# A change to a kernel

A Trainium2 kernel in raw Bass. Each change is traced through the code before it is run; then its result is given, and at the end why.

## The inputs

From the reference program:

~~~python
kernel_name = 'mk_early_fusion_d2_tok_img768_r4_3fa488'
~~~

The reference program's inputs, by name, type and shape:

~~~text
x: float32 [16, 1, 224, 224]
txt: float32 [16, 128, 192]
L0_tok_W: float32 [192, 256]
L0_attn_W_A: float32 [192, 12]
L0_attn_W_V: float32 [192, 192]
L0_attn_W_proj: float32 [192, 192]
L0_attn_b_proj: float32 [192]
L0_ffn_in_weight: float32 [768, 192]
L0_ffn_in_bias: float32 [768]
L0_ffn_out_weight: float32 [768, 192]
L1_attn_sc_token: float32 [1, 196, 192]
L1_attn_W_qkv: float32 [192, 576]
L1_attn_W_proj: float32 [192, 192]
L1_attn_b_proj: float32 [192]
L1_ffn_w_router: float32 [4, 192]
L1_ffn_gamma1: float32 [192]
L1_ffn_beta1: float32 [192]
L1_ffn_w1: float32 [1344, 192]
L1_ffn_b1: float32 [1344]
L1_ffn_w2: float32 [384, 960]
L1_ffn_b2: float32 [384]
~~~

## The kernel

This version passes the check below. Parts that the changes do not touch are left out, as marked.

~~~python
import numpy as np
import concourse.bass as bass
from concourse import mybir
from contextlib import ExitStack
B = 16
IMG, TXT, SC = 196, 128, 196
N = IMG + TXT
C = 192
P, T = 108, 3
KC = 96
KP = 128
H, D = 12, 16
NK1 = N + SC
TK1, KT1 = 104, 5
TK2, KT2 = P, T
FH = 768
FT = FH // 128
E, CAP = 4, N // 2
PAD = 8 * ((CAP + 7) // 8) - CAP
ROUNDS = (CAP + PAD) // 8
NF = N // 2 + 1
FW = 82
SCALE = float(D) ** -0.5
Q_PARTS = (0, 0, 0, 1, 1, 2)
K_PARTS = (0, 1, 2, 0, 1, 0)
GROUPS = 3
class Ring:
    def __init__(self, name, banks, fillings, signal, first):
        self.banks, self.uses, self.start, self.size = banks, [], {}, {}
        for step, uses in fillings:
            self.start[step], self.size[step] = len(self.uses), len(uses)
            self.uses += uses
        self.full = signal(name + "_full", len(self.uses), first=first)
        self.free = {e: signal(f"{name}_free_{e}", self.uses.count(e), first=first) for e in sorted(set(self.uses))}
    def skip(self, eng, who, i, step):
        if step not in self.start:
            return
        u, n = self.start[step], self.size[step]
        if who == "pe":
# ... lines 40 to 45 left out
            eng.sem_inc(self.full.sem, n)
        elif self.uses[u:u + n].count(who):
            s = self.free[who]
            eng.wait_ge(s.sem, s.at(i, self.uses[:u].count(who)))
            eng.sem_inc(s.sem, self.uses[u:u + n].count(who))
    def order(self, u):
        return self.uses[:u + 1].count(self.uses[u])
    def filled(self, eng, i, u):
        eng.wait_ge(self.full.sem, self.full.at(i, u + 1))
    def emptied(self, eng, i, u):
        s = self.free[self.uses[u]]
        eng.wait_ge(s.sem, s.at(i, self.order(u)))
    def bank(self, eng, i, u):
        if u >= 2:
            self.emptied(eng, i, u - 2)
        else:
            p = len(self.uses) - 1
            while p % 2 != u % 2:
                p -= 1
            self.emptied(eng, i - 1, p)
        return self.banks[:, u % 2, :]
    def at(self, u):
        return self.banks[:, u % 2, :]
class Signal:
    def __init__(self, sem, per, primed=1, first=0):
        self.sem, self.per, self.primed, self.first = sem, per, primed, first
    def at(self, i, n):
        return (i + self.primed) * self.per + n
def build(nc, A):
    fp32, bf16, i32 = mybir.dt.float32, mybir.dt.bfloat16, mybir.dt.int32
    ALU, ACT, AX = mybir.AluOpType, mybir.ActivationFunctionType, mybir.AxisListType
    ctx = ExitStack()
    with ctx:
        def sb(name, shape, dt=fp32):
            return ctx.enter_context(nc.sbuf_tensor(name, shape, dt))
        primed = []
        def signal(name, per=1, prime=1, first=0):
            s = Signal(ctx.enter_context(nc.semaphore(name)), per, prime - first, first)
            if per and prime:
                primed.append(s)
            return s
# ... lines 87 to 105 left out
        identb = sb("identb", [128, 128], bf16)
        dft = sb("dft", [KP, T, 2, 2, FW])
        idft = sb("idft", [KP, 2, 2, N])
        rc = sb("rc", [KP, N])
# ... lines 110 to 137 left out
        rest = sb("rest", [KC, 4, N])
        qpack = sb("qpack", [KP, H, N], bf16)
        kpack = sb("kpack", [KP, H, NK1], bf16)
        v1 = sb("v1", [KP, KT1, H, 32])
        v2 = sb("v2", [KP, KT2, H, 32])
        mxh = sb("mxh", [P, 4, T, 2])
        mx = sb("mx", [P, T, 4])
        mr = sb("mr", [P, T, 4])
        mp = sb("mp", [P, T, 3, 4], bf16)
        mT = sb("mT", [12, N], bf16)
        NP = 12
        prob = sb("prob", [128, NP, N])
        av = sb("av", [128, GROUPS, N])
        ha = sb("ha", [P, T, C])
        hc = sb("hc", [P, T, C])
        hab = sb("hab", [P, T, C])
        xna = sb("xna", [P, T, C])
        xn5 = sb("xn5", [P, T, C])
        xTa = sb("xTa", [KC, 2, N])
        lg = sb("lg", [P, T, E])
        lmx = sb("lmx", [P, T])
        nta = sb("nta", [P, T])
        pr = sb("pr", [P, T, E])
        prT = sb("prT", [E, N])
        hx = sb("hx", [P, T, C])
        yA = sb("yA", [KP, 2, N])
        pall = sb("pall", [B * E, N])
        work = sb("work", [B * E, N + PAD])
        top8 = sb("top8", [B * E, 8])
        selall = sb("selall", [B * E, N])
        gateall = sb("gateall", [B * E, N])
        sel = sb("sel", [KP, N])
        gate = sb("gate", [KP, N])
        yT = sb("yT", [KP, 2, N])
        gm = sb("gm", [P, T, C])
        acc = sb("acc", [P, T, C])
        hxb = sb("hxb", [P, T, C])
        fin = sb("fin", [P, T, C])
        lin = ctx.enter_context(nc.psum_tensor("lin", [128, 2, 512], fp32))
        mps = ctx.enter_context(nc.psum_tensor("mps", [128, 2, 512], fp32))
        sps = ctx.enter_context(nc.psum_tensor("sps", [128, 3, 512], fp32))
        aps = ctx.enter_context(nc.psum_tensor("aps", [128, 512], fp32))
        def dram(name, shape, dt=fp32):
            return nc.dram_tensor(name, shape, dt, kind="Internal").ap()
        scr = dram("scr", (2, 3, C, N), bf16)
        hx_d = dram("hx_d", (B, P, T, C))
        y_d = dram("y_d", (B, KP, 2, N))
        pr_d = dram("pr_d", (B * E, N))
        sel_d = dram("sel_d", (B, E, N))
        gate_d = dram("gate_d", (B, E, N))
        TAIL = {0: ["den"], 1: ["norm"], 3: ["proj4"], 4: ["t4"], 5: ["log"], 6: ["exp", "ln5"], 7: ["prob"],
                8: ["prt", "t5"]}
        LATE = {0: ["hidden"], 1: ["out"], 2: ["t3"], 5: ["qk"], "end": ["values"]}
        EARLY = {3: ["tok"], 6: ["t1"], 7: ["zv"], 8: ["zt"], 9: ["dft"], 12: ["inv"], 13: ["proj"], "end": ["t2"]}
        TAIL2 = {0: ["den"], 1: ["norm", "gate"], 2: ["final"]}
        MOE = {0: ["count"], 1: ["qk"], 4: ["hidden"], "end": ["values"]}
        OUT = {3: ["out"]}
        d, a = ["dve"], ["act"]
        BANKS = {"tok": a, "t1": a * 2, "zv": d + a * 2, "zt": d, "dft": d * 2, "inv": a * 2, "proj": d * 2, "t2": a * 2,
                 "hidden": a * 6, "out": d * 2, "t3": a * 2, "qk": d * 4, "values": a * 2,
                 "den": d, "norm": d * GROUPS, "proj4": d * 2, "t4": a * 2, "log": d, "prt": d, "t5": a * 2,
                 "gate": a * 2, "final": d * 2, "count": d * 2}
        def fillings(slots, streams, att=None):
            found = []
            for slot in slots:
                w = att.maxima(slot) if att else None
                if w:
                    found.append((("max", slot), d * len(w[1])))
                for stream in streams:
                    found += [(step, BANKS[step]) for step in stream.get(slot, ()) if step in BANKS]
                if w and w[2]:
                    found.append((("row", slot), a))
            return found
        class Attention:
            def __init__(self, name, kt, rows, halves, values, streams, first):
                self.kt, self.rows, self.halves, self.values = kt, rows, halves, values
                self.width = N if halves == 1 else NK1 // 2
                self.mu = 4 * T * halves
                self.units = H * kt
                self.slots = list(range(GROUPS * kt)) + ["end"]
                self.ring = Ring(name + "_mps", mps, fillings(self.slots, streams, self), signal, first)
                self.scored = signal(name + "_scored", self.units)
                self.exped = signal(name + "_exped", self.units)
                self.summed = signal(name + "_summed", self.units)
                self.copied = signal(name + "_copied", GROUPS)
                self.maxed = signal(name + "_maxed", GROUPS)
                self.rows_in = signal(name + "_rows_in", 48 * GROUPS)
                self.first = signal(name + "_first", 4)
                self.third = signal(name + "_third", 4)
                self.second = signal(name + "_second", 4)
                self.scr_in = signal(name + "_scr_in", 64)
                self.pack_in = [signal(f"{name}_pack_in{q}", 192) for q in range(GROUPS)]
            def maxima(self, slot):
                if slot == "end":
                    return None
                q, k = divmod(slot, self.kt)
                parts = self.kt - 1
                if k == parts:
                    return None
                size = self.mu // parts
                return (q + 1) % GROUPS, range(k * size, (k + 1) * size), k == parts - 1
            def batch(self, i, q):
                if q:
                    return i if has(i, 0, B - 1) else None
                return i + 1 if has(i, -1, B - 2) else None
        def has(i, lo, hi):
            return not isinstance(i, int) or lo <= i <= hi
        one = Attention("own_shared", KT1, TK1, 2, v1, [TAIL], -2)
        two = Attention("own", KT2, TK2, 1, v2, [TAIL2], -1)
        back, last = one.ring, two.ring
        front = Ring("front", lin, fillings(one.slots, [LATE, EARLY]), signal, -2)
        moe = Ring("moe", lin, fillings(two.slots, [OUT, MOE]), signal, -1)
        F, R, M, O = front.start, back.start, moe.start, last.start
        def streams_of(i, second):
            if second:
                return [(TAIL2, last, i - 1, has(i, 1, B)), (OUT, moe, i, has(i, 0, B - 1)),
                        (MOE, moe, i + 1, has(i, -1, B - 2))]
            return [(TAIL, back, i - 1, has(i, 1, B)), (LATE, front, i + 1, has(i, -1, B - 2)),
                    (EARLY, front, i + 2, has(i, -2, B - 3))]
        def iteration(eng, who, i, second, quad, maxima, rows, step):
            att = two if second else one
            for slot in att.slots:
                if has(i, 0, B - 1):
                    quad(att, i, slot)
                w = att.maxima(slot)
# ... lines 263 to 277 left out
        def loops(eng, run, second):
            for i in range(-1 if second else -2, 1):
                run(i)
            with eng.Fori(1, B - 1 if second else B - 2) as i:
                run(i)
            for i in range(B - 1 if second else B - 2, B + 1):
                run(i)
# ... lines 285 to 312 left out
        SETUP_POOL, SETUP_DVE = 11, 13
        block = ctx.enter_context(nc.Block())
        LOADS = [
            (w_tok, A["w_tok"]), (w_a, A["w_a"]), (w_v0, A["w_v0"]), (w_p0, A["w_p0"]),
            (w_in, A["w_in"]), (b_in, A["b_in"]), (w_out, A["w_out"]), (w_qkv, A["w_qkv"]),
            (w_r, A["w_r"]), (gamma, A["gamma"]), (beta, A["beta"]), (w_1, A["w_1"]),
            (w_2, A["w_2"]), (ident, A["ident"]), (dft, A["dft"]), (idft, A["idft"]),
            (spread, A["spread"]), (gather, A["gather"]), (emask, A["emask2"]), (emaskc, A["emask"])]
        NLOAD = len(LOADS) + 3 * H + 3 + 1
        def tiles2(bank):
            return bank.rearrange("p (t c) -> p t c", t=2)[:, :, 0:C]
        @block.sync
        def _(sp):
# ... lines 326 to 332 left out
                sp.dma_start(w_p1[r:r + D, hd // 4, :], A["w_p1"][hd * D:(hd + 1) * D, :]).then_inc(loads.sem, 16)
                for s in range(2):
                    sp.dma_start(w_2a[r:r + D, s, hd // 4, :],
                                 A["w_2a"][s, hd * D:(hd + 1) * D, :]).then_inc(loads.sem, 16)
            sp.dma_start(b_p0[:, :], A["b_p0"].partition_broadcast(P)).then_inc(loads.sem, 16)
            sp.dma_start(b_p1[:, :], A["b_p1"].partition_broadcast(P)).then_inc(loads.sem, 16)
            sp.dma_start(b_2[:, :, :], A["b_2"].partition_broadcast(P)).then_inc(loads.sem, 16)
            sp.dma_start(xS[0:KC, :, N:NK1], A["sc"]).then_inc(loads.sem, 16)
            sp.wait_ge(setup_dve.sem, SETUP_DVE)
            sp.wait_ge(sc_pieces.sem, 2)
            for m in range(2):
                sp.dma_start(scr[1, :, m * KC:(m + 1) * KC, 0:SC].rearrange("s p n -> p s n"),
                             piece[:, 2 + m, :, 0:SC]).then_inc(sc_scr.sem, 16)
            sp.wait_ge(sc_scr.sem, 32)
            for r, s in enumerate(K_PARTS):
                sp.dma_start(kpack[r * D:(r + 1) * D, :, N:NK1],
                             scr[1, s, :, 0:SC].rearrange("(h d) n -> d h n", d=D)).then_inc(sc_pack.sem, 16)
            sp.wait_ge(sc_pack.sem, 16 * 6)
            def to_dram(att, j):
                sp.wait_ge(att.pack_in[-1].sem, att.pack_in[-1].at(j - 1, 192))
                for m in range(4):
                    sp.wait_ge(att.third.sem, att.third.at(j, m + 1))
                    sp.dma_start(scr[m // 2, :, (m % 2) * KC:(m % 2 + 1) * KC, :].rearrange("s p n -> p s n"),
                                 piece[:, m, :, :]).then_inc(att.scr_in.sem, 16)
                sp.wait_ge(att.scr_in.sem, att.scr_in.at(j, 64))
                sp.sem_inc(gate_sp.sem)
            def pack(att, j, q):
                sp.sem_inc(gate_sp.sem)
                sp.wait_ge(att.exped.sem, att.exped.at(j - 1, 4 * att.kt * (q + 1)))
                for r in range(6):
                    for side, dst, which in ((0, qpack, Q_PARTS[r]), (1, kpack, K_PARTS[r])):
                        sp.dma_start(dst[r * D:(r + 1) * D, 4 * q:4 * q + 4, 0:N],
                                     scr[side, which, 64 * q:64 * q + 64, :].rearrange("(h d) n -> d h n", d=D)
                                     ).then_inc(att.pack_in[q].sem, 16)
            def max_rows(att, i, slot):
                q = att.maxima(slot)[0]
                if att.batch(i, q) is None:
                    return
                att.ring.emptied(sp, i, att.ring.start["row", slot])
                for s in range(3):
                    sp.dma_start(qpack[6 * D + s:6 * D + s + 1, 4 * q:4 * q + 4, :],
                                 mT[4 * s:4 * s + 4, :]).then_inc(att.rows_in.sem, 16)
            def first_loop(i):
                j = i - 1
                max_rows(one, i, KT1 - 2)
                if has(i, 1, B):
                    sp.wait_ge(hx_ready.sem, hx_ready.at(j, 1))
                    sp.dma_start(hx_d[j], hx[:, :, :]).then_inc(spilled.sem, 16)
                if has(i, -1, B - 2):
                    to_dram(one, i + 1)
                if has(i, 1, B):
                    back.emptied(sp, i, R["prt"])
                    sp.sem_inc(gate_sp.sem)
                    sp.dma_start(pr_d[bass.ds(j * E, E), :], prT[:, :]).then_inc(spilled.sem, 16)
                    back.emptied(sp, i, R["t5"] + 1)
                    sp.dma_start(y_d[j], yA[:, :, :]).then_inc(spilled.sem, 16)
                max_rows(one, i, 2 * KT1 - 2)
                if has(i, -1, B - 2):
                    pack(one, i + 1, 0)
                    pack(one, i + 1, 1)
                max_rows(one, i, 3 * KT1 - 2)
                if has(i, -1, B - 2):
                    pack(one, i + 1, 2)
            loops(sp, first_loop, False)
            sp.wait_ge(spilled.sem, spilled.at(B - 1, 48))
            sp.dma_start(pall[:, :], pr_d[:, :]).then_inc(picks_in.sem, 16)
            sp.wait_ge(picked.sem, 2)
            sp.dma_start(sel_d.rearrange("b e n -> (b e) n"), selall[:, :]).then_inc(picks_out.sem, 16)
            sp.dma_start(gate_d.rearrange("b e n -> (b e) n"), gateall[:, :]).then_inc(picks_out.sem, 16)
            sp.wait_ge(picks_out.sem, 32)
            def second_loop(i):
                if has(i, -1, B - 2):
                    moe.filled(sp, i - 1, M["values"] + 1)
                    sp.dma_start(yT[:, :, :], y_d[i + 1]).then_inc(moe_in.sem, 16)
                    sp.dma_start(sel[0:E, :], sel_d[i + 1]).then_inc(moe_in.sem, 16)
                max_rows(two, i, KT2 - 2)
                if has(i, 1, B):
                    sp.wait_ge(fin_ready.sem, fin_ready.at(i - 1, 1))
                    sp.dma_start(A["out"][i - 1].rearrange("(t p) c -> p t c", p=P), fin[:, :, :]).then_inc(stored.sem, 16)
                if has(i, 0, B - 1):
                    sp.dma_start(gate[0:E, :], gate_d[i]).then_inc(tail_in.sem, 16)
                    sp.dma_start(hxb[:, :, :], hx_d[i]).then_inc(tail_in.sem, 16)
                if has(i, -1, B - 2):
                    to_dram(two, i + 1)
                max_rows(two, i, 2 * KT2 - 2)
                if has(i, -1, B - 2):
                    pack(two, i + 1, 0)
                    pack(two, i + 1, 1)
                max_rows(two, i, 3 * KT2 - 2)
                if has(i, -1, B - 2):
                    pack(two, i + 1, 2)
            loops(sp, second_loop, True)
            sp.wait_ge(stored.sem, stored.at(B - 1, 16))
        @block.gpsimd
        def _(pool):
            for n, (x, value) in enumerate(((w_p1[:, :, :], 0.0), (w_2a[:, :, :, :], 0.0), (xS[KC:KP, :, :], 0.0),
                                            (v1[:, :, :, :], 0.0), (v2[:, :, :, :], 0.0), (kpack[KC:KP, :, :], 0.0),
                                            (yA[KC:KP, :, :], 0.0), (v1[:, :, :, D:D + 1], 1.0),
                                            (v2[:, :, :, D:D + 1], 1.0), (kpack[6 * D:6 * D + 3, :, :], 1.0),
                                            (yA[KC:KC + 1, :, :], 1.0))):
                if n:
                    pool.wait_ge(setup_pool.sem, n)
                nc.gpsimd.memset(x, value).then_inc(setup_pool.sem, 1)
            for m in range(2, 4):
                pool.wait_ge(sc_rest.sem, m - 1)
                nc.gpsimd.tensor_copy(piece[:, m, 1, 0:SC], rest[:, m, 0:SC]).then_inc(sc_mid.sem, 1)
                pool.wait_ge(sc_mid.sem, m - 1)
                nc.gpsimd.tensor_tensor(piece[:, m, 2, 0:SC], rest[:, m, 0:SC], piece[:, m, 1, 0:SC],
                                        ALU.subtract).then_inc(sc_pieces.sem, 1)
            pool.wait_ge(loads.sem, 16 * NLOAD)
            def load_x(j):
                front.filled(pool, j - 3, F["tok"])
                front.emptied(pool, j - 3, F["proj"] + 1)
                pool.dma_start(pT[:, :, :], A["x"][j]).then_inc(x_in.sem, 16)
                pool.dma_start(hin[IMG - P:P, 1, :], A["txt"][j, 0:2 * P - IMG, :]).then_inc(x_in.sem, 16)
                pool.dma_start(hin[:, 2, :], A["txt"][j, 2 * P - IMG:TXT, :]).then_inc(x_in.sem, 16)
            def biased_input(j):
                front.emptied(pool, j - 2, F["tok"])
                pool.wait_ge(x_in.sem, x_in.at(j, 48))
                for t in range(T):
                    done = nc.gpsimd.tensor_tensor(hb[:, t, :], hin[:, t, :], b_p0[:, :], ALU.add)
                done.then_inc(hb_ready.sem, 1)
            def parts(att, ring, j):
                for m in range(4):
                    ring.emptied(pool, j - 1, ring.start["qk"] + m)
                    pool.wait_ge(att.scr_in.sem, att.scr_in.at(j, 0))
                    pool.sem_inc(gate_pool.sem)
                    nc.gpsimd.tensor_copy(piece[:, m, 1, :], rest[:, m, :]).then_inc(att.second.sem, 1)
                    pool.wait_ge(att.second.sem, att.second.at(j, m + 1))
                    nc.gpsimd.tensor_tensor(piece[:, m, 2, :], rest[:, m, :], piece[:, m, 1, :],
                                            ALU.subtract).then_inc(att.third.sem, 1)
            def first_loop(i):
                if has(i, -2, B - 3):
                    load_x(i + 2)
                if has(i, 1, B):
                    pool.wait_ge(lna_done.sem, lna_done.at(i - 1, 1))
                    pool.wait_ge(spilled.sem, spilled.at(i - 1, 0))
                    nc.gpsimd.tensor_tensor(hx[:, :, :], ha[:, :, :], xna[:, :, :], ALU.add).then_inc(hx_ready.sem, 1)
                if has(i, 0, B - 1):
                    back.emptied(pool, i, R["proj4"] + 1)
                    pool.wait_ge(hc_ready.sem, hc_ready.at(i, 1))
                    for t in range(T):
                        done = nc.gpsimd.tensor_tensor(hab[:, t, :], hc[:, t, :], b_p1[:, :], ALU.add)
                    done.then_inc(hab_ready.sem, 1)
                if has(i, -1, B - 2):
                    front.emptied(pool, i, F["out"] + 1)
                    pool.wait_ge(hab_ready.sem, hab_ready.at(i, 1))
                    pool.sem_inc(gate_pool.sem)
                    nc.gpsimd.tensor_copy(hc[:, :, :], h[:, :, :]).then_inc(hc_ready.sem, 1)
                    parts(one, front, i + 1)
                if has(i, -2, B - 3):
                    biased_input(i + 2)
            loops(pool, first_loop, False)
# ... lines 486 to 490 left out
        def _(act):
# ... lines 492 to 497 left out
            act.wait_ge(setup_pool.sem, SETUP_POOL)
            nc.scalar.copy(v1[0:TK1, KT1 - 1, :, 0:D],
                           mps[0:TK1, 0, 0:C].rearrange("p (h d) -> p h d", d=D)).then_inc(setup_act.sem, 1)
            def transposed(ring, i, step, dst):
                for k in range(2):
                    u = ring.start[step] + k
                    ring.filled(act, i, u)
                    nc.scalar.copy(dst[0:KC, k, 0:N], ring.at(u)[0:KC, 0:N]).then_inc(ring.free["act"].sem, 1)
            def hidden(ring, i, bias):
                for f in range(FT):
                    u = ring.start["hidden"] + f
                    ring.filled(act, i, u)
                    nc.scalar.activation(g[:, f, :], ring.at(u)[:, 0:N], ACT.Gelu,
                                         bias=b_in[:, f:f + 1] if bias else 0.0).then_inc(ring.free["act"].sem, 1)
            def first_parts(att, ring, j, i):
                for m in range(4):
                    u = ring.start["qk"] + m
                    ring.filled(act, i, u)
                    act.wait_ge(att.scr_in.sem, att.scr_in.at(j, 0))
                    nc.scalar.copy(piece[:, m, 0, :], ring.at(u)[0:KC, 0:N]).then_inc(att.first.sem, 1)
            def values(att, ring, j, i, nt):
                act.wait_ge(att.summed.sem, att.summed.at(j, 0))
                for k in range((nt + 1) // 2):
                    u = ring.start["values"] + k
                    ring.filled(act, i, u)
                    for s in range(min(2, nt - 2 * k)):
                        done = nc.scalar.copy(att.values[0:att.rows, 2 * k + s, :, 0:D],
                                              tiles2(ring.at(u))[0:att.rows, s, :].rearrange("p (h d) -> p h d", d=D))
                    done.then_inc(ring.free["act"].sem, 1)
            def first_step(j, i, step):
                if step == "tok":
                    front.filled(act, i, F["tok"])
                    act.wait_ge(x_in.sem, x_in.at(j, 48))
                    b = tiles2(front.at(F["tok"]))
                    nc.scalar.copy(hin[:, 0, :], b[0:P, 0, :])
                    nc.scalar.copy(hin[0:IMG - P, 1, :], b[0:IMG - P, 1, :]).then_inc(front.free["act"].sem, 1)
                elif step in ("t1", "t2"):
                    transposed(front, i, step, xT)
                elif step == "zv":
                    act.wait_ge(nmz_ready.sem, nmz_ready.at(j, 1))
                    nc.scalar.activation(zexp[:, :], front.at(F["zv"])[0:H, 0:N], ACT.Exp, bias=nmz[:, 0:1],
                                         accum_out=zsum[:, 0:1]).then_inc(zexp_ready.sem, 1)
                    for k, tiles in ((0, slice(0, 2)), (1, slice(2, 3))):
                        u = F["zv"] + 1 + k
                        front.filled(act, i, u)
                        nc.scalar.copy(vz[0:P, tiles, 0:C], tiles2(front.at(u))[0:P, 0:2 - k]).then_inc(front.free["act"].sem, 1)
                elif step == "inv":
                    transposed(front, i, step, aT)
                elif step == "hidden":
                    hidden(front, i, True)
                elif step == "t3":
                    transposed(front, i, step, xS)
                elif step == "qk":
                    first_parts(one, front, j, i)
                elif step == "values":
                    values(one, front, j, i, 4)
                elif step == "t4":
                    transposed(back, i, step, xTa)
                elif step == "exp":
                    act.wait_ge(lg_ready.sem, lg_ready.at(j, 1))
                    nc.scalar.activation(pr[:, :, :], lg[:, :, :], ACT.Exp).then_inc(pe_ready.sem, 1)
                elif step == "t5":
                    act.wait_ge(spilled.sem, spilled.at(j, 0))
                    for k in range(2):
                        u = R["t5"] + k
                        back.filled(act, i, u)
                        nc.scalar.activation(yA[0:KC, k, :], back.at(u)[0:KC, 0:N], ACT.Identity,
                                             bias=beta[:, k:k + 1], scale=gamma[:, k:k + 1]).then_inc(back.free["act"].sem, 1)
            def second_step(j, i, step):
                if step == "hidden":
                    moe.filled(act, i, M["out"] + 1)
                    hidden(moe, i, False)
                elif step == "qk":
                    first_parts(two, moe, j, i)
                elif step == "values":
                    values(two, moe, j, i, 3)
                elif step == "gate":
                    act.wait_ge(fin_ready.sem, fin_ready.at(j, 0))
                    for k, tiles in ((0, slice(0, 2)), (1, slice(2, 3))):
                        u = O["gate"] + k
                        last.filled(act, i, u)
                        nc.scalar.copy(gm[:, tiles, :], tiles2(last.at(u))[0:P, 0:2 - k]).then_inc(last.free["act"].sem, 1)
            def quad(att, i, slot):
                if slot == "end":
                    return
                for n in range(4 * slot, 4 * slot + 4):
                    act.wait_ge(att.scored.sem, att.scored.at(i, n + 1))
                    act.wait_ge(att.summed.sem, att.summed.at(i, n - NP + 1))
                    nc.scalar.activation(prob[0:att.rows, n % NP, :], sps[0:att.rows, n % 3, 0:N], ACT.Exp,
                                         scale=SCALE).then_inc(att.exped.sem, 1)
            def maxima(att, i, b, slot):
                pass
            def rows(att, i, b, slot):
                q, u = att.maxima(slot)[0], att.ring.start["row", slot]
                att.ring.filled(act, i, u)
                act.wait_ge(att.rows_in.sem, att.rows_in.at(b, 48 * q))
                nc.scalar.copy(mT[:, :], att.ring.at(u)[0:12, 0:N // 2].bitcast(bf16)).then_inc(att.ring.free["act"].sem, 1)
# ... lines 595 to 597 left out
        def _(dve):
            for x in (xT[KC:KP, :, :], aT[KC:KP, :, :], vz[KC:KP, :, :], of[64:KP, :, :, :], rc[:, :], sel[:, :],
                      gate[:, :], qpack[KC:KP, :, :], prob[KC:KP, :, :]):
                nc.vector.memset(x, 0.0).then_inc(setup_dve.sem, 1)
            dve.wait_ge(loads.sem, 16 * NLOAD)
# ... lines 603 to 613 left out
            def link(ins):
                links[0] += 1
                ins.then_inc(dve_link.sem, 1)
                dve.wait_ge(dve_link.sem, links[0])
            def restart():
                links[0] = 0
                dve.sem_clear(dve_link.sem)
# ... lines 621 to 638 left out
            def residual(ring, i, step, dst, add):
                u = ring.start[step]
                for k in range(2):
                    ring.filled(dve, i, u + k)
                    t = slice(0, 2) if k == 0 else slice(2, 3)
                    nc.vector.tensor_tensor(dst[:, t, :], tiles2(ring.at(u + k))[0:P, 0:2 - k, :], add[:, t, :],
                                            ALU.add).then_inc(ring.free["dve"].sem, 1)
                ring.emptied(dve, i, u + 1)
            def rests(att, ring, j, i):
                for m in range(4):
                    u = ring.start["qk"] + m
                    ring.filled(dve, i, u)
                    dve.wait_ge(att.first.sem, att.first.at(j, m + 1))
                    dve.wait_ge(att.third.sem, att.third.at(j, 0))
                    nc.vector.tensor_tensor(rest[:, m, :], ring.at(u)[0:KC, 0:N], piece[:, m, 0, :],
                                            ALU.subtract).then_inc(ring.free["dve"].sem, 1)
            def first_step(j, i, step):
                free = front.free["dve"].sem
                if step == "tok":
                    front.emptied(dve, i, F["tok"])
                    layernorm(hin, xn, 1e-5, ln_done)
                elif step == "zv":
                    front.filled(dve, i, F["zv"])
                    nc.vector.tensor_reduce(nmz[:, 0:1], front.at(F["zv"])[0:H, 0:N], AX.X, ALU.max,
                                            negate=True).then_inc(nmz_ready.sem, 1)
                    dve.wait_ge(zexp_ready.sem, zexp_ready.at(j, 1))
                    link(nc.vector.reciprocal(zrec[:, :], zsum[:, :]))
                    nc.vector.tensor_scalar(zexp[:, :], zexp[:, :], zrec[:, 0:1], 1.0 / N, ALU.mult,
                                            ALU.mult).then_inc(free, 1)
                elif step == "zt":
                    front.filled(dve, i, F["zt"])
                    nc.vector.tensor_copy(vz[0:P, :, C:C + H], front.at(F["zt"])[0:P, 0:T * H]
                                          .rearrange("p (t h) -> p t h", t=T)).then_inc(free, 1)
                elif step == "dft":
                    vr, vi = (front.at(F["dft"] + s)[0:FW].rearrange("p (f c) -> p f c", f=2) for s in range(2))
                    front.filled(dve, i, F["dft"])
                    link(nc.vector.tensor_copy(zf[:, 0, :, :], vr[:, :, C:C + H]))
                    front.filled(dve, i, F["dft"] + 1)
                    link(nc.vector.tensor_copy(zf[:, 1, :, :], vi[:, :, C:C + H]))
                    def times(dst, v, part):
                        for f in range(2):
                            done = nc.vector.tensor_tensor(
                                dst[:, f, :].rearrange("p (h d) -> p h d", d=D),
                                v[:, f, 0:C].rearrange("p (h d) -> p h d", d=D),
                                zf[:, part, f, :].rearrange("p (h a) -> p h a", a=1).broadcast_to([FW, H, D]), ALU.mult)
                        return done
# ... lines 685 to 688 left out
                    times(tb, vr, 1).then_inc(free, 1)
                    front.emptied(dve, i, F["dft"] + 1)
                    nc.vector.tensor_tensor(of[0:FW, 1], ta[:, :, :], tb[:, :, :], ALU.subtract).then_inc(of_ready.sem, 1)
                elif step == "proj":
                    dve.wait_ge(hb_ready.sem, hb_ready.at(j, 1))
                    residual(front, i, step, h, hb)
                    layernorm(h, xn, 1e-5, ln_done)
                elif step == "out":
                    residual(front, i, step, h, h)
                    layernorm(h, xn, 1e-5, ln_done)
                elif step == "qk":
                    rests(one, front, j, i)
                elif step == "den":
                    invert(back, i)
                elif step == "norm":
                    normalise(one, i)
                elif step == "proj4":
                    dve.wait_ge(hab_ready.sem, hab_ready.at(j, 1))
                    dve.wait_ge(hx_ready.sem, hx_ready.at(j, 0))
                    residual(back, i, step, ha, hab)
                    layernorm(ha, xna, 1e-5, lna_done)
                elif step == "ln5":
                    dve.wait_ge(lna_done.sem, lna_done.at(j, 1))
                    layernorm(xna, xn5, 1e-6, lna_done)
                elif step == "log":
                    u = R["log"]
                    back.filled(dve, i, u)
                    lgp = back.at(u)[0:P, 0:T * E].rearrange("p (t e) -> p t e", t=T)
# ... lines 717 to 721 left out
                    nc.vector.tensor_copy(nta[:, :], lmx[:, :]).then_inc(lg_ready.sem, 1)
                elif step == "prob":
                    dve.wait_ge(pe_ready.sem, pe_ready.at(j, 1))
                    link(nc.vector.tensor_reduce(lmx[:, :], pr[:, :, :], AX.X, ALU.add))
# ... lines 726 to 728 left out
                    done.then_inc(pr_ready.sem, 1)
                elif step == "prt":
                    u = R["prt"]
                    back.filled(dve, i, u)
                    dve.wait_ge(spilled.sem, spilled.at(j, 0))
                    nc.vector.tensor_copy(prT[:, :], back.at(u)[0:E, 0:N]).then_inc(back.free["dve"].sem, 1)
            def invert(ring, i):
                u = ring.start["den"]
                ring.filled(dve, i, u)
                nc.vector.reciprocal(rc[0:H, :], ring.at(u)[0:H, 0:N]).then_inc(ring.free["dve"].sem, 1)
            def normalise(att, i):
                ring, u = att.ring, att.ring.start["norm"]
                for q in range(GROUPS):
                    ring.filled(dve, i, u + q)
                    nc.vector.tensor_tensor(av[:, q, :], av[:, q, :], ring.at(u + q)[:, 0:N],
                                            ALU.mult).then_inc(ring.free["dve"].sem, 1)
            def quad(att, i, slot):
                n = GROUPS * att.kt if slot == "end" else slot
                if n and n % att.kt == 0:
                    q = n // att.kt - 1
                    dve.wait_ge(att.summed.sem, att.summed.at(i, 4 * n))
                    nc.vector.tensor_copy(av[:, q, :], aps[:, 0:N]).then_inc(att.copied.sem, 1)
# ... lines 751 to 771 left out
            def rows(att, i, b, slot):
                pass
            def first_loop(i):
                restart()
                iteration(dve, "dve", i, False, quad, maxima, rows, first_step)
# ... lines 777 to 787 left out
            def second_step(j, i, step):
                if step == "count":
                    dve.wait_ge(moe_in.sem, moe_in.at(j, 32))
                    for k in range(2):
                        u = M["count"] + k
                        moe.filled(dve, i, u)
                        nc.vector.tensor_tensor(yT[:, k, :], yT[:, k, :], moe.at(u)[:, 0:N],
                                                ALU.mult).then_inc(moe.free["dve"].sem, 1)
                elif step == "qk":
                    rests(two, moe, j, i)
                elif step == "out":
                    for k in range(2):
# ... lines 800 to 803 left out
                        done.then_inc(moe.free["dve"].sem, 1)
                elif step == "den":
                    invert(last, i)
                elif step == "norm":
                    normalise(two, i)
                elif step == "final":
                    residual(last, i, step, acc, acc)
                    last.emptied(dve, i, O["gate"] + 1)
                    dve.wait_ge(tail_in.sem, tail_in.at(j, 32))
                    dve.wait_ge(stored.sem, stored.at(j, 0))
                    link(nc.vector.tensor_tensor(fin[:, :, :], acc[:, :, :], gm[:, :, :], ALU.mult))
                    nc.vector.tensor_tensor(fin[:, :, :], fin[:, :, :], hxb[:, :, :], ALU.add).then_inc(fin_ready.sem, 1)
            def second_loop(i):
                restart()
                iteration(dve, "dve", i, True, quad, maxima, rows, second_step)
            loops(dve, second_loop, True)
        @block.tensor
        def _(pe):
# ... lines 822 to 830 left out
            for k in range(2):
                done = mm(mps[0:TK1, 0, 0:C], xS[:, k, (KT1 - 1) * TK1:NK1], w_qkv[:, k, 2 * C:], start=k == 0, stop=k == 1)
            done.then_inc(setup_pe.sem, 1)
            pe.wait_ge(setup_act.sem, 1)
            pe.wait_ge(sc_rest.sem, 2)
            pe.wait_ge(sc_pack.sem, 16 * 6)
            def transposes(ring, j, i, step, src, signals, n):
                pe.wait_ge(signals.sem, signals.at(j, n))
                for c in range(2):
                    b = ring.bank(pe, i, ring.start[step] + c)
                    for t in range(T):
                        done = nc.tensor.transpose(b[0:KC, t * P:(t + 1) * P],
                                                   src[:, t, c * KC:(c + 1) * KC], ident[0:P, 0:P])
                    done.then_inc(ring.full.sem, 1)
            def by_token(ring, i, u, acts, weights, rows, nt):
                for t in range(nt):
                    if t % 2 == 0:
                        b = ring.bank(pe, i, u + t // 2)
                    for k, (x, w) in enumerate(zip(acts, weights)):
                        done = mm(tiles2(b)[0:rows, t % 2, :], x[:, t * rows:(t + 1) * rows], w,
                                  start=k == 0, stop=k == len(acts) - 1)
                    if t % 2 == 1 or t == nt - 1:
                        done.then_inc(ring.full.sem, 1)
            def by_channel(ring, i, step, x, w, c0, size, count):
                for m in range(count):
                    b = ring.bank(pe, i, ring.start[step] + m)
                    c = c0 + m * size
                    for k in range(2):
                        done = mm(b[0:size, 0:N], w[:, k, c:c + size], x[:, k, 0:N], start=k == 0, stop=k == 1)
                    done.then_inc(ring.full.sem, 1)
            def quad(att, i, slot):
                kt, rows = att.kt, att.rows
                n4 = GROUPS * kt if slot == "end" else slot
                if n4 == 0:
                    ring = front if att is one else moe
                    ring.emptied(pe, i - 1, ring.start["values"] + 1)
                if n4 < GROUPS * kt:
                    q, k = divmod(n4, kt)
# ... lines 869 to 874 left out
                if n4 > 0:
# ... lines 876 to 878 left out
                    for n in range(4 * n4 - 4, 4 * n4):
                        j = n % 4
                        pe.wait_ge(att.exped.sem, att.exped.at(i, n + 1))
                        mm(aps[32 * j:32 * j + 32, 0:N], att.values[:, k, 4 * q + j, :], prob[:, n % NP, :],
                           start=k == 0, stop=k == kt - 1).then_inc(att.summed.sem, 1)
            def maxima(att, i, b, slot):
                q, units, complete = att.maxima(slot)
                if units[0] == 0:
                    pe.wait_ge(att.pack_in[q].sem, att.pack_in[q].at(b, 192))
                for u, n in enumerate(units, att.ring.start["max", slot]):
                    hd, t, s = n // (T * att.halves), n // att.halves % T, n % att.halves
                    bank = att.ring.bank(pe, i, u)
                    mm(bank[0:P, 0:att.width], qpack[0:6 * D, 4 * q + hd, t * P:(t + 1) * P],
                       kpack[0:6 * D, 4 * q + hd, s * att.width:(s + 1) * att.width],
                       start=True, stop=True).then_inc(att.ring.full.sem, 1)
            def rows(att, i, b, slot):
                bank = att.ring.bank(pe, i, att.ring.start["row", slot])
                pe.wait_ge(att.maxed.sem, att.maxed.at(b, att.maxima(slot)[0] + 1))
                pe.sem_inc(gate_pe.sem)
                for t in range(T):
                    done = nc.tensor.transpose(bank[0:12, t * (P // 2):(t + 1) * (P // 2)].bitcast(bf16),
                                               mp[:, t].rearrange("p s h -> p (s h)"), identb[0:P, 0:P])
                done.then_inc(att.ring.full.sem, 1)
            def denominators(att, j, i):
                b = att.ring.bank(pe, i, att.ring.start["den"])
                for q in range(GROUPS):
                    pe.wait_ge(att.copied.sem, att.copied.at(j, q + 1))
                    done = mm(b[0:H, 0:N], gather[:, q, :], av[:, q, :], start=q == 0, stop=q == GROUPS - 1)
                done.then_inc(att.ring.full.sem, 1)
            def spread_out(ring, i):
                ring.emptied(pe, i, ring.start["den"])
                for q in range(GROUPS):
                    b = ring.bank(pe, i, ring.start["norm"] + q)
                    mm(b[:, 0:N], spread[:, q, :], rc[:, :], start=True, stop=True).then_inc(ring.full.sem, 1)
            def pair(x, w, c0=0):
                return [x[:, k, :] for k in range(2)], [w[:, k, c0:] for k in range(2)]
            def first_step(j, i, step):
                u = F.get(step, R.get(step))
                if step == "tok":
                    pe.wait_ge(x_in.sem, x_in.at(j, 48))
                    b = front.bank(pe, i, u)
# ... lines 920 to 923 left out
                    done.then_inc(front.full.sem, 1)
                elif step == "t1":
                    transposes(front, j, i, step, xn, ln_done, 1)
                elif step == "zv":
                    front.emptied(pe, i, F["t1"] + 1)
                    b = front.bank(pe, i, u)
                    for k in range(2):
                        done = mm(b[0:H, 0:N], w_a[:, k, :], xT[:, k, :], start=k == 0, stop=k == 1)
                    done.then_inc(front.full.sem, 1)
                    by_token(front, i, u + 1, *pair(xT, w_v0), P, T)
                elif step == "zt":
                    b = front.bank(pe, i, u)
                    front.emptied(pe, i, F["zv"])
                    pe.sem_inc(gate_pe.sem)
                    for t in range(T):
                        done = nc.tensor.transpose(b[0:P, t * H:(t + 1) * H], zexp[:, t * P:(t + 1) * P], ident[0:H, 0:H])
                    done.then_inc(front.full.sem, 1)
                elif step == "dft":
                    for part in range(2):
                        b = front.bank(pe, i, u + part)
                        front.emptied(pe, i, F["zt"])
                        for f in range(2):
                            for t in range(T):
                                done = mm(b[0:FW, 256 * f:256 * f + C + H], dft[:, t, part, f, :], vz[:, t, :],
                                          start=t == 0, stop=t == T - 1)
                        done.then_inc(front.full.sem, 1)
                elif step == "inv":
                    pe.wait_ge(of_ready.sem, of_ready.at(j, 1))
                    for m in range(2):
# ... lines 953 to 956 left out
                        done.then_inc(front.full.sem, 1)
                elif step == "proj":
                    front.emptied(pe, i, F["inv"] + 1)
                    by_token(front, i, u, *pair(aT, w_p0), P, T)
                elif step == "t2":
                    transposes(front, j, i, step, xn, ln_done, 2)
                elif step == "hidden":
                    front.emptied(pe, i - 1, F["t2"] + 1)
                    by_channel(front, i, step, xT, w_in, 0, 128, FT)
                elif step == "out":
                    front.emptied(pe, i, F["hidden"] + FT - 1)
                    by_token(front, i, u, [g[:, k, :] for k in range(FT)], [w_out[:, k, :] for k in range(FT)], P, T)
                elif step == "t3":
                    transposes(front, j, i, step, xn, ln_done, 3)
                elif step == "qk":
                    front.emptied(pe, i, F["t3"] + 1)
                    by_channel(front, i, step, xS, w_qkv, 0, KC, 4)
                elif step == "values":
                    by_token(front, i, u, *pair(xS, w_qkv, 2 * C), TK1, 4)
                elif step == "den":
                    denominators(one, j, i)
                elif step == "norm":
                    spread_out(back, i)
                elif step == "proj4":
                    back.emptied(pe, i, R["norm"] + GROUPS - 1)
                    by_token(back, i, u, [av[:, k, :] for k in range(GROUPS)], [w_p1[:, k, :] for k in range(GROUPS)], P, T)
                elif step == "t4":
                    transposes(back, j, i, step, xna, lna_done, 1)
                elif step == "log":
                    back.emptied(pe, i, R["t4"] + 1)
                    b = back.bank(pe, i, u)
                    for t in range(T):
# ... lines 989 to 991 left out
                    done.then_inc(back.full.sem, 1)
                elif step == "prt":
                    b = back.bank(pe, i, u)
                    pe.wait_ge(pr_ready.sem, pr_ready.at(j, 1))
                    for t in range(T):
                        done = nc.tensor.transpose(b[0:E, t * P:(t + 1) * P], pr[:, t, :], ident[0:P, 0:P])
                    done.then_inc(back.full.sem, 1)
                elif step == "t5":
                    transposes(back, j, i, step, xn5, lna_done, 2)
            def second_step(j, i, step):
                if step == "count":
                    pe.wait_ge(moe_in.sem, moe_in.at(j, 32))
                    for m in range(2):
                        b = moe.bank(pe, i, M["count"] + m)
                        mm(b[:, 0:N], emask[:, m * KP:(m + 1) * KP], sel[:, :], start=True, stop=True).then_inc(moe.full.sem, 1)
                elif step == "qk":
                    moe.emptied(pe, i, M["count"] + 1)
                    by_channel(moe, i, step, yT, w_1, FH, KC, 4)
                elif step == "hidden":
                    by_channel(moe, i, step, yT, w_1, 0, 128, FT)
                elif step == "values":
                    by_token(moe, i, M["values"], *pair(yT, w_1, FH + 2 * C), P, T)
                elif step == "out":
                    moe.emptied(pe, i - 1, M["hidden"] + FT - 1)
                    by_token(moe, i, M["out"], [g[:, f, :] for f in range(FT)], [w_2[:, 0, f, :] for f in range(FT)], P, T)
                elif step == "den":
                    denominators(two, j, i)
                elif step == "norm":
                    spread_out(last, i)
                elif step == "gate":
                    pe.wait_ge(tail_in.sem, tail_in.at(j, 32))
                    by_token(last, i, O["gate"], [gate[:, :]], [emaskc[:, :]], P, T)
                elif step == "final":
                    last.emptied(pe, i, O["norm"] + GROUPS - 1)
                    by_token(last, i, O["final"], [av[:, k, :] for k in range(GROUPS)],
                             [w_2a[:, 0, k, :] for k in range(GROUPS)], P, T)
            loops(pe, lambda i: iteration(pe, "pe", i, False, quad, maxima, rows, first_step), False)
            loops(pe, lambda i: iteration(pe, "pe", i, True, quad, maxima, rows, second_step), True)
def kernel(**inputs):
# ... lines 1031 to 1035 left out
    def rows(w, r):
        return w.reshape(-1, r, w.shape[1]).transpose(1, 0, 2)
    def padded(w, axis=0):
        pad = [(0, 0)] * w.ndim
        pad[axis] = (0, KP - w.shape[axis])
        return _np.pad(w, pad)
# ... lines 1042 to 1046 left out
    weight = _np.where((k % (N // 2)) == 0, 1.0, 2.0)[:, None]
    dft = both.reshape(2, 2, FW, T, P).transpose(4, 3, 0, 1, 2)
    idft = (both * weight / N).reshape(2, 2, FW, N).transpose(2, 0, 1, 3)
    width = C // 2 ** (E - 1 - _np.arange(E))
# ... lines 1051 to 1058 left out
    arrays = {
# ... lines 1060 to 1080 left out
        "ident": _np.eye(128, dtype=_np.float32),
        "dft": padded(dft.astype(_np.float32)),
        "idft": padded(idft.astype(_np.float32)),
        "spread": padded(spread.astype(_np.float32)),
# ... lines 1085 to 1091 left out
    for name, v in arrays.items():
        v = _np.ascontiguousarray(v)
        ins[f"in_{name}"] = v
        aps[name] = nc.dram_tensor(f"in_{name}", v.shape, _mybir.dt.from_np(v.dtype), kind="ExternalInput").ap()
    aps["out"] = nc.dram_tensor("out_0", (B, N, C), _mybir.dt.float32, kind="ExternalOutput").ap()
# ... lines 1097 to 1100 left out
~~~

## The check

Each version is built for the chip and then run in the instruction-level simulator with its race detector on. The run must end, and the outputs must be finite and agree with the reference within bounds. A version can fail by a data race, a semaphore race, a deadlock, NaN or inf, wrong values, a read of memory that it has not written, or a refusal by the build. The simulator fills memory that was never written with NaN and refuses most reads of bytes that still belong to an earlier tile.

## Change 1, to the kernel above

~~~diff
--- before.py
+++ after.py
@@ -185,13 +185,12 @@
         pr_d = dram("pr_d", (B * E, N))
         sel_d = dram("sel_d", (B, E, N))
         gate_d = dram("gate_d", (B, E, N))
-        TAIL = {0: ["den"], 1: ["norm"], 3: ["proj4"], 4: ["t4"], 5: ["log"], 6: ["exp", "ln5"], 7: ["prob"],
-                8: ["prt", "t5"]}
-        LATE = {0: ["hidden"], 1: ["out"], 2: ["t3"], 5: ["qk"], "end": ["values"]}
-        EARLY = {3: ["tok"], 6: ["t1"], 7: ["zv"], 8: ["zt"], 9: ["dft"], 12: ["inv"], 13: ["proj"], "end": ["t2"]}
-        TAIL2 = {0: ["den"], 1: ["norm", "gate"], 2: ["final"]}
-        MOE = {0: ["count"], 1: ["qk"], 4: ["hidden"], "end": ["values"]}
-        OUT = {3: ["out"]}
+        TAIL = {0: ["den"], 1: ["norm"], 4: ["proj4"], 6: ["t4"], 7: ["log"], 8: ["exp"], 9: ["ln5", "prob"], 11: ["prt", "t5"]}
+        LATE = {0: ["hidden"], 3: ["out"], 5: ["t3"], 6: ["qk"], "end": ["values"]}
+        EARLY = {8: ["tok"], 9: ["t1"], 10: ["zv"], 11: ["zt"], 12: ["dft"], 13: ["inv"], 14: ["proj"], "end": ["t2"]}
+        TAIL2 = {0: ["den"], 2: ["norm", "gate"], 3: ["final"]}
+        MOE = {0: ["count"], 1: ["qk"], 5: ["hidden"], "end": ["values"]}
+        OUT = {4: ["out"]}
         d, a = ["dve"], ["act"]
         BANKS = {"tok": a, "t1": a * 2, "zv": d + a * 2, "zt": d, "dft": d * 2, "inv": a * 2, "proj": d * 2, "t2": a * 2,
                  "hidden": a * 6, "out": d * 2, "t3": a * 2, "qk": d * 4, "values": a * 2,
~~~

### Trace

1. The diff, hunk by hunk (one hunk, six tables):
 - `TAIL`: proj4 3→4, t4 4→6, log 5→7, exp 6→8, ln5 6→9, prob 7→9, prt and t5 8→11. Touches ring `back` (bank pair `mps`), `ha`, `xna`, `xn5`, `pr`, `prT`, `yA`, `av`.
 - `LATE`: out 1→3, t3 2→5, qk 5→6. Ring `front` (`lin`), `h`, `xn`, `xS`, `piece`, `rest`.
 - `EARLY`: tok 3→8, t1 6→9, zv 7→10, zt 8→11, dft 9→12, inv 12→13, proj 13→14. Ring `front`, `hin`, `xT`, `vz`, `aT`, `h`.
 - `TAIL2`: norm and gate 1→2, final 2→3. Ring `last` (`mps`), `av`, `gm`, `acc`, `fin`.
 - `MOE`: hidden 4→5. Ring `moe`, `g`.
 - `OUT`: 3→4. Ring `moe`, `g`, `acc`.
 No tile, shape or instruction is added, so space and operand legality are unchanged.

2. Ring numbering. `fillings(...)` builds `start` from the same tables, and `F`, `R`, `M`, `O` look steps up by name. For each slot the order is maxima, streams, row. With KT1 = 5 the slots are 0..14 and "end"; rows fall on slots 3, 8 and 13, since `k == parts - 1` with parts = 4. The ring indices therefore follow the new order consistently. Part of `iteration` and `skip` is left out; `fillings` fixes the order that the ring needs.

3. `LATE`/`EARLY` on the vector queue. `ln_done` for a batch is raised at tok, proj and, one trip later, out. Within trip i the order is now out (slot 3, batch i+1, third), tok (slot 8, batch i+2, first), proj (slot 14, second). The waits `transposes(front, j, i, step, xn, ln_done, 3)`, then 1, then 2 see the same sequence. Does tok overwrite `xn` before t3 reads it? tok is filled after qk's four fillings, and qk has `front.emptied(pe, i, F["t3"] + 1)`; the vector side waits `front.emptied(dve, i, F["tok"])`. That closes it.

4. `xT` is written by t2 at "end", read by hidden at slot 0, and rewritten by t1 at slot 9. The copy in t1 waits for a filling that PE issues after hidden. PE matmuls complete in program order, as the Trainium skill's TensorE page states, so the overwrite is ordered.

5. `proj4` at slot 4 reads `av` (batch i-1). The next write of `av[:, 0]` is the vector `quad` at slot 5: `if n and n % att.kt == 0` with n = 5. It waits `summed.at(i, 20)`, whose last increments come from PE's quad at slot 5, after proj4 on PE. Ordered, with one slot to spare.

6. The pool queue, trip i: `load_x`, the `hx` add (needs proj4 at slot 4), `hab`, `hc` (out at slot 3), `parts` (qk at slot 6), `biased_input` (tok at slot 8). Each wait names a step no earlier engine queue holds behind a later pool action: proj at slot 14 needs `hb_ready`, which comes after tok at slot 8. No cycle here.

7. The sync queue in the first loop is fixed and was not changed. In order:
 - `max_rows(one, i, KT1 - 2)`: row of slot 3.
 - spill of `hx`, then `to_dram(one, i + 1)`: qk, now slot 6.
 - `back.emptied(sp, i, R["prt"])` and the store to `pr_d`.
 - `back.emptied(sp, i, R["t5"] + 1)` and the store to `y_d`.
 - `max_rows(one, i, 2 * KT1 - 2)`: row of slot 8.
 Before the change prt and t5 were in slot 8, and streams precede the row there. Now they are in slot 11, three slots after that row.

8. Question: does anything between slots 8 and 11 need the row DMAs of slot 8? `maxima(8)` gives q = 4 - 2 = 2 by `(q + 1) % GROUPS` with q = 1, batch i. The DMAs write `qpack[6 * D + s, 8:12, :]`, that is partitions 72 to 74 of heads 8 to 11, and raise `rows_in` by 48. PE's quad at slot 10 has `q, k = divmod(10, 5)` = (2, 0): it begins scoring the heads of group 2, batch i, which are these heads.

9. The score lines and their waits (869 to 874) are left out. What do printed lines force? The only printed wait on `rows_in` is ACT's `att.rows_in.at(b, 48 * q)` in `rows`. At slot 8 it asks for 96, which covers groups 0 and 1 only; the next, at slot 13, asks for `at(i + 1, 0)`, after slot 10. So no printed path orders the group 2 rows before PE's slot 10 read. The base passes under a race detector, and the row constants are stored in `qpack` for the score matmul to pair with the ones in `kpack[6 * D:6 * D + 3]`. The score matmul therefore must wait for `rows_in` to reach 144 of batch i, directly among the omitted lines.

10. The trip i = 1, first with both a tail batch (0) and an attention batch (1):
 - PE reaches slot 10 and waits for `rows_in` of batch 1 to reach 144; 96 is there, from groups 0 and 1.
 - SP stands at `back.emptied(sp, 1, R["prt"])`.
 - That increment comes from the vector copy into `prT`, behind `back.filled(dve, i, u)`.
 - The filling is made by PE's prt transposes in slot 11, behind slot 10 on PE's queue.
 PE waits for SP, SP for DVE, DVE for PE. At i = 0 the block is skipped by `has(i, 1, B)` and there is no such wait in SP's queue. From i = 1 the cycle does not depend on timing.

11. Second loop, KT2 = 3, rows at slots 1, 4, 7. SP waits `fin_ready` (final, slot 3) and `to_dram` (qk, slot 1) before `max_rows` of slot 4, whose group 2 is scored from slot 6; no similar cycle.

12. `final` at slot 3, however, shares the slot with the vector `quad` for n = 3, which runs first: `nc.vector.tensor_copy(av[:, q, :], aps[:, 0:N])` with q = 0, after `summed.at(i, 12)`. PE reaches 12 in its own quad at slot 3, before it issues `final`, which reads `av[:, 0, :]` for batch i-1. Nothing printed makes the copy wait for that read, and it overwrites the normalised data. At slot 2 `final` preceded PE's slot 3 matmuls, which ordered it. This is a second fault: a race in the second loop.

13. `OUT` at 4 and hidden at 5 keep their order: `moe.filled(act, i, M["out"] + 1)` guards `g`, and `acc` is written by out after final on the vector queue. Clean.

14. Ranking. The cycle at i = 1 of the first loop is met on every schedule, before the second loop starts. The `av` race lies behind it. The forecast is a deadlock in the first loop; it rests on the inferred `rows_in` wait in PE's quad, and if that were somehow absent the version would still fail by a race.

Verdict before the run: it deadlocks (chance of passing: 3 in 100).

### Result

The version deadlocked.

~~~text
DeadlockException: Deadlock detected!
simulate(): machine quiescent with 6 timeline(s) still parked — deadlock:
  Core 0: PE waits for SP, SP waits for DVE, DVE waits for PE.
  The program has branches, so an instruction said to be still to come may never run.
  Core 0: PE is stuck at I-7900 (RegisterAlu, just before kernel.py:872): own_shared_rows_in (Sem108) is 384 and must be >= 432. SP I-316 (DMACopy, kernel.py:372) adds 16 on each pass of its loop, and SP is stuck in that loop at I-365; 23 more instructions would add to it.
  Core 0: SP is stuck at I-365 (EventSemaphore, just before kernel.py:385): own_shared_mps_free_dve (Sem102) is 375 and must be >= 388. DVE I-3968 (TensorReduce, kernel.py:756) adds 1 on each pass of its loop, and DVE is stuck in that loop at I-4440; 239 more instructions would add to it.
  Core 0: DVE is stuck at I-4440 (TensorCopy, kernel.py:749): own_shared_summed (Sem105) is 156 and must be >= 160. PE I-7350 (Matmult, kernel.py:881) adds 1 on each pass of its loop, and PE is stuck in that loop at I-7900; 179 more instructions would add to it.
  Core 0: ACT is stuck at I-1909 (EventSemaphore, just before kernel.py:585): own_shared_scored (Sem103) is 160 and must be >= 161. PE I-7232 (Matmult, kernel.py:872) adds 1 on each pass of its loop, and PE is stuck in that loop at I-7900; 179 more instructions would add to it.
  ... the rest is left out
~~~

## Trying a fix

Steps 8 to 10 found it: own_shared_rows_in is 384 of 432, batch 1 lacking its third 48; SP waits for 388, prt's release; DVE's copy waits for own_shared_summed 160. PE's slot 10 also needs pack 0. Step 12's av race needs final ahead of slot 3.

~~~diff
--- before.py
+++ after.py
@@ -189,5 +189,5 @@
         LATE = {0: ["hidden"], 3: ["out"], 5: ["t3"], 6: ["qk"], "end": ["values"]}
         EARLY = {8: ["tok"], 9: ["t1"], 10: ["zv"], 11: ["zt"], 12: ["dft"], 13: ["inv"], 14: ["proj"], "end": ["t2"]}
-        TAIL2 = {0: ["den"], 2: ["norm", "gate"], 3: ["final"]}
+        TAIL2 = {0: ["den"], 2: ["norm", "gate", "final"]}
         MOE = {0: ["count"], 1: ["qk"], 5: ["hidden"], "end": ["values"]}
         OUT = {4: ["out"]}
@@ -380,4 +380,8 @@
                 if has(i, -1, B - 2):
                     to_dram(one, i + 1)
+                max_rows(one, i, 2 * KT1 - 2)
+                if has(i, -1, B - 2):
+                    pack(one, i + 1, 0)
+                    pack(one, i + 1, 1)
                 if has(i, 1, B):
                     back.emptied(sp, i, R["prt"])
@@ -386,8 +390,4 @@
                     back.emptied(sp, i, R["t5"] + 1)
                     sp.dma_start(y_d[j], yA[:, :, :]).then_inc(spilled.sem, 16)
-                max_rows(one, i, 2 * KT1 - 2)
-                if has(i, -1, B - 2):
-                    pack(one, i + 1, 0)
-                    pack(one, i + 1, 1)
                 max_rows(one, i, 3 * KT1 - 2)
                 if has(i, -1, B - 2):
~~~

SP now issues the slot 8 rows and packs 0 and 1, whose exped waits end with slot 9, before waiting for slot 11. Semaphore totals stay the same, and spilled is next awaited for the following batch. final in slot 2 reads av before PE's slot 3 sums permit the copy. The remaining risk is a left-out wait or an ordering that only the race detector exposes; a pass is likely. Chance of passing: 85 in 100.

The patched version passed the check.

The run confirms that the two edits together pass; neither was tested alone, and the patched version was not run on a chip. The SP reorder cures the cycle and keeps "prt" in slot 11. The `TAIL2` hunk gives up the later slot for "final". "Step 12's av race" is misnamed: the bank wait for "final" follows the vector copy, so the printed order gives wrong values.

## Why change 1 failed

The deciding rule comes from the code and the message: each engine's queue is in order, so a queue may not wait for a later step while an earlier slot needs an entry behind that wait. Before the change "prt" and "t5" ran in slot 8, ahead of that slot's row and of slot 10's needs. The Trainium skill's hang page lists unsatisfiable waits as a cause, so a chip would hang too (not run).

The second fault has its own rule: an operand in `av` must be read before its buffer takes the next batch. With "final" in slot 2, PE read `av[:, 0, :]` before the slot 3 sums that release the copy. No run showed this fault by itself.

The trace in hindsight. Steps 7 to 10 decided it: SP's fixed order against PE's slot 10. Step 9 inferred the 144 wait from left-out lines; PE's stuck wait settles that.

Step 8 is false in "partitions 72 to 74": 6·D = 96, so 96 to 98. Its "q = 4 - 2" is not the code either: `divmod(8, 5)` gives (1, 3), then (1 + 1) % 3 = 2. Step 5 is false in "with one slot to spare": slot 4 is the last safe place, since at slot 5 the vector copy would precede proj4.

Step 10's chain holds, but DVE parked earlier than the prT copy, at slot 10's copy out of `aps`. Step 12's `av` fault was never run alone; by the printed order it would be wrong values rather than the race that steps 12 and 14 name, since `ring.bank` for "final" waits for a slot 3 maximum that the vector queue empties after its copy. The patched version has "final" back at slot 2 and lacks it.

Step 14 is false in that the forecast "rests on the inferred `rows_in` wait". A printed wait closes the same cycle: `maxima(10)` gives group 0, so PE's slot 10 also waits for `pack_in[0]` of batch i + 1, and in the failing version `pack(one, i + 1, 0)` stands behind the prt wait in SP's queue too.

To carry over. When steps move between slots in a table, compare the new slots with every hand-ordered queue that waits on those steps, and ask whether a later entry in that queue is needed by an earlier slot.
